# A change to a kernel

A Trainium2 kernel in raw Bass. Each change is traced through the code before it is run; then its result is given, and at the end why.

## The inputs

The reference program's inputs, by name, type and shape:

~~~text
L0_attn_x: float32 [4, 512, 512]
L0_attn_Wq: float32 [512, 512]
L0_attn_bq: float32 [512]
L0_attn_Wk: float32 [512, 512]
L0_attn_bk: float32 [512]
L0_attn_Wv: float32 [512, 512]
L0_attn_bv: float32 [512]
L0_attn_Wo: float32 [512, 512]
L0_attn_bo: float32 [512]
L0_ffn_SU_ug: float32 [512]
L0_ffn_SU_dp: float32 [2048]
L0_ffn_Wscale_ug: float32 [4096]
L0_ffn_Wscale_dp: float32 [512]
L0_ffn_W_up: float32 [2048, 512]
L0_ffn_W_gate: float32 [2048, 512]
L0_ffn_W_down: float32 [512, 2048]
L0_c: float32 [4, 512]
L0_wmod: float32 [512, 3072]
~~~

## The kernel

This version passes the check below. Parts that the changes do not touch are left out, as marked.

~~~python
from contextlib import ExitStack
import numpy as np
import concourse.bass as bass
from concourse import mybir
F32 = mybir.dt.float32
F32R = mybir.dt.float32r
ALU = mybir.AluOpType
ACT = mybir.ActivationFunctionType
AX = mybir.AxisListType
P = 128
B = 4
T = 512
H = 512
NT = T // P
KB = H // P
NH = 16
HS = H // NH
HG = P // HS
G = NH // HG
U = HG * NT
# ... lines 21 to 42 left out
def hadamard(n):
    h = np.ones((1, 1), np.float32)
    while h.shape[0] < n:
        h = np.block([[h, h], [h, -h]])
    return h.astype(np.float32)
def build_program(nc, a, stop=4):
    ctx = ExitStack()
    def sem(name):
        return ctx.enter_context(nc.semaphore(name))
    def dram(name, shape):
        return nc.dram_tensor(name, shape, F32, kind="Internal").ap()
    with ctx:
        out_gate_d = dram("out_gate_d", (B, H))
        attn_d = dram("attn_d", (B, G, P, T))
        ga_d = dram("ga_d", (B, 2 * H))
        x1_d = dram("x1_d", (B, NT, P, H))
        wd_d = dram("wd_d", (KB, P, INTER))
        def keep(name, shape, dt=F32):
            return ctx.enter_context(nc.sbuf_tensor(name, shape, dt))
        ident = keep("ident", [P, P])
        had = keep("had", [P, P], F32R)
        cols = keep("cols", [P, R_N])
        modc = keep("modc", [P, 4, KB, B])
        ffn_scale = keep("ffn_scale", [P, 2, IB])
        neg_half = keep("neg_half", [P, NT])
        bank = [ctx.enter_context(nc.psum_tensor(f"bank{i}", [P, 512], F32)) for i in range(8)]
        pair_w = [keep(f"pair_w_{part}", [P, KB, H], F32R) for part in ("hi", "lo")]
        pair_x = [keep(f"pair_x_{part}", [P, KB, T], F32R) for part in ("hi", "lo")]
        mod_acc_at = nc.sbuf_base
        mod_acc = keep("mod_acc", [P, H])
        tile_a = keep("tile_a", [P, 4, H])
        tile_b = keep("tile_b", [P, 4, H])
        arena_at = nc.sbuf_base
        arena = keep("arena", [P, 4 * NT, H])
# ... lines 77 to 83 stand in the diff
        if stop >= 3:
            h2_hi = keep("h2_hi", [P, KB, B * T], F32R)
            h2_lo = keep("h2_lo", [P, KB, B * T], F32R)
            raw_ug = keep("raw_ug", [P, 2, EB, H])
            raw_dn = keep("raw_dn", [P, KB, EB * P])
            wd_t_hi = keep("wd_t_hi", [P, H], F32R)
            tensors = dict(
                ident=ident, had=had, cols=cols, modc=modc, neg_half=neg_half, attn_d=attn_d, mod_acc=mod_acc,
# ... lines 92 to 105 stand in the diff
            return ctx.enter_context(nc.sbuf_tensor(name, shape, dt))
        w_hi, w_lo = ([t["pair_w"][part]] + [sb(f"w{n}_{name}", [P, KB, H], F32R) for n in "kv"]
                      for part, name in enumerate(("hi", "lo")))
        rope = [sb(f"rope_{n}", [P, T]) for n in ("cos", "sin")]
        xt = t["tile_a"]
        stats = sb("stats", [P, NT, 6])
        mean_var = sb("mean_var", [P, NT, 2])
        var_eps = sb("var_eps", [P, NT])
        rstd = sb("rstd", [P, NT])
        ht_f = sb("ht_f", [P, 2, T])
        ht = (t["pair_x"], t["pair_o"])
        qk_raw = sb("qk_raw", [P, 2, T])
        qk_swap = sb("qk_swap", [P, 2, T])
        qk_rot = sb("qk_rot", [P, 2, 2, T])
        bv_wide = sb("bv_wide", [P, H])
        v_sb = t["arena"][:, 2 * NT:4 * NT, :].rearrange("p (i t) n -> p i t n", i=2)
        probs = sb("probs", [P, HG, T])
        probs_t = [sb(f"probs_t{pair}", [P, HG, 2 * (pair + 1), 2 * P]) for pair in range(2)]
        neg_max = sb("neg_max", [P, 2, U])
        row_sum = sb("row_sum", [P, 2, U])
        row_inv = sb("row_inv", [P, U])
        inv_wide = sb("inv_wide", [P, NT, HG, HS])
        inv_t = sb("inv_t", [P, T])
        attn_out = sb("attn_out", [P, 2, T])
        rows = sb("rows", [P, P])
        had_raw = sb("had_raw", [P, P])
        silu_c = sb("silu_c", [P, KB, HS])
        mod_w = t["tile_b"]
        wdn = sb("wdn", [P, 2, INTER])
        wo_raw = mod_w
        gab = t["gab"]
        out_scale = gab[:, 2, :]
        ot_parts = ((w_hi[2], w_lo[2]), (w_hi[1], w_lo[1]), t["pair_o"], t["pair_w"])
        ot_raw = [t["tile_a"][:]] + [wdn[:, i, :].rearrange("p (k n) -> p k n", k=KB) for i in range(2)]
        wo_hi, wo_lo = t["pair_x"]
        mod_w01 = wdn[:].rearrange("p i (k n) -> p (i k) n", n=2 * H)
        s_bank, turn_bank, pr, vo = bank[0:HG], bank[HG:HG + 2], bank[6], bank[7]
        names = ("w_loaded0 w_loaded1 w_loaded2 head_loaded0 head_loaded1 tables_loaded w_split_hi w_split_lo v_split head_hi head_lo x_loaded stats_done aggr_done "
                 "vareps_done rstd_done normed pr_done qk_free v_free bv_loaded turned turn_free ht_hi_done ht_split swapped "
                 "sin_done cos_done rotated sc_done neg_max_done "
                 "exp_done masked av_done vo_free inv_done wide_done attn_stored0 attn_stored1 "
                 "ot_loaded0 ot_loaded1 ot_loaded2 ot_hi_done0 ot_hi_done1 ot_hi_done2 ot_hi_done3 "
                 "ot_split0 ot_split1 ot_split2 ot_split3 x0_loaded x1_loaded x2_loaded x_ready gab_loaded "
                 "o_free o_added x1_stored0 wo_loaded wo_hi_done wo_split out_scale_loaded gate_chain gates_ready "
                 "gates_stored ident_loaded rows_loaded scale_rows_loaded mod_loaded had_loaded cols_psum cols_done silu_done c_zero "
                 "mod_psum mod_rows modc_psum modc_done bias_scaled scale_done mod_added "
# ... lines 152 to 158 stand in the diff
                 raw_b[:, 1, :].rearrange("p (k n) -> p k n", k=KB))
        w_rest = (slice(P, H), slice(P, H), slice(0, H))
        x_by_batch = a["L0_attn_x"].rearrange("b (t p) h -> b p t h", p=P)
        GA, GB = slice(0, B), slice(3 * HS, 3 * HS + B)
        gate, gate_size = ht_f[:, 0, :], ht_f[:, 1, :]
        wd_rows = a["L0_ffn_W_down"].rearrange("(k p) n -> k p n", p=P)
        mod_rows_by_block = a["L0_wmod"].rearrange("(k p) (i n) -> k p i n", p=P, n=H)[:, :, 2:6, :]
        M = B * G
        NORM_AT = {(0, 1): (1, 0), (0, 2): (1, 1), (0, 3): (1, 2), (1, 0): (1, 3)}
        for nb in range(2, B):
            m0 = (nb - 1) * G
            NORM_AT.update({(m0 - 1, 2): (nb, 0), (m0 - 1, 3): (nb, 1), (m0, 0): (nb, 2), (m0, 2): (nb, 3)})
        MOD_AT = {(1, 3): 0, (2, 3): 1, (5, 3): 2, (6, 3): 3}
        def projections(m, q):
            if m == 0:
                return ((("k", 1, 0, 12), ("v", 0, 0, 12)), (("v", 1, 0, 12), ("v", 2, 0, 12)),
                        (("v", 3, 0, 12),), (("q", 2, 0, 12),))[q]
            if m == M - 1:
                return (("o", 3, 0, 9), ("o", 3, 9, 12), ("o", 4, 0, 12), ("o", 5, 0, 12))[q],
            last = {M - 3: (("q", M - 1), ("o", 0)), M - 2: (("o", 1), ("o", 2))}.get(m, (("v", m + 3), ("q", m + 2)))
            return (("k", m + 1, 0, 9), ("k", m + 1, 9, 12), last[0] + (0, 12), last[1] + (0, 12))[q],
        FLY_LEVELS, FLY_PIECES = 4, 4
        FLIES = FLY_LEVELS * FLY_PIECES
        FLY_AT = {}
        for k in range(KB):
            rounds = [(3 * k + i, q) for i in range(3) for q in range(NT) if (0, 2) <= (i, q) <= (2, 2)]
            for at in rounds:
                done = sum(len(pieces) for block, pieces in FLY_AT.values() if block == k)
# ... lines 187 to 191 left out
        PROJECTED = {use: i + 1 for i, use in enumerate(
# ... lines 193 to 199 left out
        def turn_uses():
            yield from (("norm", 0, kb) for kb in range(KB))
            for m in range(M):
                b, g = divmod(m, G)
                for q in range(NT):
                    u0 = m * U + q * HG
# ... lines 206 to 218 left out
            yield from (("probs", M * U - 2), ("probs", M * U - 1), ("inv", M - 1))
# ... lines 220 to 227 left out
        @block.sync
        def _(sp):
# ... lines 230 to 249 left out
            def load_ot(b):
                for i in range(2):
                    sp.wait_ge(s[f"attn_stored{i}"], 16 * (b + 1) * G // 2)
                sp.dma_start(ot_raw[b], t["attn_d"][b].rearrange("g p t -> p g t")).then_inc(s[f"ot_loaded{b}"], 16)
            def load_gates(b):
                sp.dma_start(gab[:, 2 * (b % 2):2 * (b % 2) + 2, :].rearrange("p i n -> p (i n)"),
                             t["ga_d"][b].partition_broadcast(P)).then_inc(s["gab_loaded"], 16)
# ... lines 257 to 265 left out
            for m in range(M):
                b, g = divmod(m, G)
# ... lines 268 to 275 left out
                if m == G:
# ... lines 277 to 297 left out
                if m == 13:
                    sp.wait_ge(s["ot_split0"], KB)
                    sp.dma_start(x_home(t, 2), x_by_batch[2]).then_inc(s["x2_loaded"], 16)
# ... lines 301 to 309 left out
            sp.wait_ge(s["o_added"], NT)
            sp.dma_start(t["x1_d"][0].rearrange("t p h -> p t h"), x_home(t, 0)).then_inc(s["x1_stored0"], 16)
            sp.wait_ge(s["x_ready"], NT)
            load_gates(2)
            sp.wait_ge(s["x1_stored0"], 16)
            sp.wait_ge(s["x2_loaded"], 16)
            sp.wait_ge(s["gab_loaded"], 16 * 3)
            sp.wait_ge(s["had_loaded"], 16)
        @block.tensor
        def _(pe):
            def project(kind, m, lo, hi):
                w, b = "qkvo".index(kind), m // G
                cs = slice(m % G * P, (m % G + 1) * P)
# ... lines 323 to 327 left out
                if lo == 0:
# ... lines 329 to 334 left out
                    elif (kind, m) == ("k", M - 1):
                        pe.wait_ge(s["o_free"], 1)
                    elif kind == "o" and m < 2:
                        pe.wait_ge(s["qk_free"], qk_freed("qk"[m], M - 1))
                    elif kind == "o" and m < 6:
                        pe.wait_ge(s["o_free"], m)
                    elif kind == "o":
                        pe.wait_ge(s["exp_done"], M * U)
# ... lines 343 to 360 left out
                for i in range(lo, hi):
# ... lines 362 to 364 left out
                    if kind == "v" and m and m % G == 0 and i % 3 == 0:
# ... lines 366 to 370 left out
                if hi == len(passes):
                    ins.then_inc(s["pr_done"], 1)
# ... lines 373 to 395 left out
            def scores(m, q):
                if m or q:
                    pe.wait_ge(s["exp_done"], m * U + q * HG)
# ... lines 399 to 405 left out
            def sums(m, pair):
# ... lines 407 to 409 left out
                pe.wait_ge(s["v_free"], (m // G + 1) * NT)
                pe.wait_ge(s["masked"], m * U + 2 * (pair + 1) * HG)
                for j in range(end + 1):
                    skip = P if j == end else 0
                    for h in range(HG):
                        hs = slice(h * HS, (h + 1) * HS)
                        ins = nc.tensor.matmul(vo[hs, 2 * pair * P + skip:2 * (pair + 1) * P], v_sb[:, m // G % 2, j, m % G * P + h * HS:m % G * P + (h + 1) * HS],
                                               probs_t[pair][:, h, j, skip:2 * P], start=j == 0, stop=j == end)
                ins.then_inc(s["av_done"], 1)
            def probs_transposes(uu):
                pe.wait_ge(s["exp_done"], uu + 1)
                out = turn_into("probs", uu)
                for j in range(uu % U // HG + 1):
# ... lines 423 to 450 left out
            for m in range(M):
                b, g = divmod(m, G)
                for q in range(NT):
                    u0 = m * U + q * HG
# ... lines 455 to 484 left out
            probs_transposes(M * U - 2)
            probs_transposes(M * U - 1)
# ... lines 487 to 491 left out
        @block.scalar
        def _(act):
# ... lines 494 to 524 left out
            def evac_qk(m, which):
                act.wait_ge(s["pr_done"], PROJECTED["qk"[which], m])
                if m:
                    act.wait_ge(s["rotated"], 2 * (m - 1) + which + 1)
                col = (R_BQ, R_BK)[which] + m % G
# ... lines 530 to 541 left out
            def evac_probs(uu):
                m, u = divmod(uu, U)
# ... lines 544 to 557 left out
            def exponent(uu):
                m, u = divmod(uu, U)
# ... lines 560 to 576 left out
            for m in range(M):
                b, g = divmod(m, G)
                for q in range(NT):
                    u0 = m * U + q * HG
# ... lines 581 to 603 left out
            for h in range(HG):
                evac_probs(M * U - HG + h)
            act.wait_ge(s["pr_done"], PROJECTED["k", M - 1])
            act.wait_ge(s["ot_loaded2"], 16)
            for kb in range(KB):
                if kb == 1:
                    evac_inv(M - 1)
                nc.scalar.activation(ot_parts[2][0][:, kb, :], ot_raw[2][:, kb, :], ACT.Copy).then_inc(s["ot_hi_done2"], 1)
        @block.vector
        def _(dve):
# ... lines 614 to 638 left out
            def split_norm(b, kb):
                if b >= 2 and kb == 0:
                    dve.wait_ge(s["pr_done"], PROJECTED["k", (b - 1) * G - 1])
# ... lines 642 to 657 left out
            def add_v_bias(n):
                dve.wait_ge(s["pr_done"], PROJECTED["v", n])
# ... lines 660 to 663 left out
            def inverse(m):
                dve.wait_ge(s["exp_done"], (m + 1) * U)
# ... lines 666 to 705 left out
            def split_wo_hi(kb):
                if kb == 0:
                    dve.wait_ge(s["wo_loaded"], 16)
                    dve.wait_ge(s["pr_done"], PROJECTED["k", 3 * G - 1])
                nc.vector.tensor_copy(wo_hi[:, kb, :], wo_raw[:, kb, :]).then_inc(s["wo_hi_done"], 1)
            def split_ot_hi(b, kb):
                if kb == 0:
                    dve.wait_ge(s["pr_done"], PROJECTED[("v", "k", "k", "q")[b], M - 1])
                    if b < B - 1:
                        dve.wait_ge(s[f"ot_loaded{b}"], 16)
                if b == B - 1:
                    dve.wait_ge(s["vo_free"], b * G + kb + 1)
                raw = ot_raw[b][:, kb, :] if b < B - 1 else attn_out[:, kb % 2, :]
                nc.vector.tensor_copy(ot_parts[b][0][:, kb, :], raw).then_inc(s[f"ot_hi_done{b}"], 1)
            def gate_output(i):
                dve.wait_ge(s["pr_done"], PROJECTED["o", i])
                if i == 0:
                    dve.wait_ge(s["gab_loaded"], 16 * 2)
                if i >= 2:
                    dve.wait_ge(s["o_added"], i - 1)
                out = s_bank[i - 6] if i >= 6 else pr
                nc.vector.tensor_tensor(ht_f[:, i % 2, :], out[:], gab[:, 2 * (i // NT), :], ALU.mult).then_inc(s["o_free"], 1)
            def add_output(i):
                dve.wait_ge(s["o_free"], i + 1)
                dve.wait_ge(s["x_ready"], i + 1)
                x = x_home(t, i // NT)[:, i % NT, :]
                nc.vector.tensor_tensor(x, x, ht_f[:, i % 2, :], ALU.add).then_inc(s["o_added"], 1)
# ... lines 733 to 776 left out
            for m in range(M):
                b, g = divmod(m, G)
                ahead = b < B - 1
                for q in range(NT):
                    u0 = m * U + q * HG
# ... lines 782 to 797 left out
                    if q == 1:
# ... lines 799 to 808 left out
                        if m == G + 1:
# ... lines 810 to 888 left out
        @block.gpsimd
        def _(pool):
# ... lines 891 to 918 left out
            def add_bias(i):
                pool.wait_ge(s[f"x{i // NT}_loaded"], 16)
                if i == 0:
                    pool.wait_ge(s["gab_loaded"], 16 * 2)
                x = x_home(t, i // NT)[:, i % NT, :]
                nc.gpsimd.tensor_tensor(x, x, gab[:, 2 * (i // NT) + 1, :], ALU.add).then_inc(s["x_ready"], 1)
            def mask(uu):
                u = uu % U
# ... lines 927 to 929 left out
                nc.gpsimd.affine_select(out=v, in_=v, compare_op=ALU.is_ge, fill=0.0, base=0,
                                        pattern=[[1, P]], channel_multiplier=-1).then_inc(s["masked"], 1)
# ... lines 932 to 955 left out
            for m in range(M):
                b, g = divmod(m, G)
                for q in range(NT):
                    u0 = m * U + q * HG
                    if (m, q) == (0, 1):
                        power(1)
                    if b < B - 2 and (g, q) == (2, 2):
                        power(b + 2)
                    if u0:
                        mask(u0 - 4)
                        mask(u0 - 3)
                    if m < M - 1:
                        (rope_cos, rope_add)[q % 2](m + 1, q // 2)
                    if u0:
                        mask(u0 - 2)
                        mask(u0 - 1)
                    if (m, q) in FLY_AT:
                        k, pieces = FLY_AT[m, q]
                        for i in pieces:
                            fly(k, i)
                    for kb in POOL_WO.get((m, q), ()):
                        split_wo_lo(kb)
                    for of, kb in POOL_OT.get((m, q), ()):
                        split_ot_lo(of, kb)
                    for i in POOL_X.get((m, q), ()):
                        add_bias(i)
            for h in range(HG):
                mask(M * U - HG + h)
# ... lines 984 to 989 stand in the diff
        for kb in range(KB):
            ins = nc.tensor.transpose(out[:, kb * P:(kb + 1) * P], t["raw_ug"][:, which, ib, kb * P:(kb + 1) * P],
                                      t["ident"][:])
    elif j % 2 == 0:
        ib = j // 2 - EB
        for ht in range(KB):
            ins = nc.tensor.transpose(out[:, ht * P:(ht + 1) * P], t["raw_dn"][:, ht, ib * P:(ib + 1) * P], t["ident"][:])
    else:
        for i, part in enumerate(wd_t):
            ins = nc.tensor.matmul(out[:], t["had"][:], part, start=i == 0, stop=i == 1)
    return ins
def weight_parts(wd_t, slot, j):
    if j < 2 * EB:
        which, ib = divmod(j, EB)
        return [w[:, which, :, ib * P:(ib + 1) * P] for w in slot[0:2]]
    if j % 2 == 0:
        return wd_t
    return [w[:, j // 2 - EB, :] for w in slot[2:4]]
def weight_source(j, out):
    return out[:].rearrange("p (k n) -> p k n", k=KB) if j < 2 * EB else out[:]
def slice_rows(a, t):
# ... lines 1011 to 1017 stand in the diff
            return ctx.enter_context(nc.sbuf_tensor(name, shape, dt))
        wo_hi, wo_lo = t["pair_x"]
        ot_parts = {2: t["pair_o"], 3: t["pair_w"]}
        wd_t = [t["wd_t_hi"][:], nc.alloc_sbuf_tensor_at("wd_t_lo", [P, H], F32R, offset=t["mod_acc_at"])[:]]
        gab = t["gab"]
        act_f = sb("act_f", [P, 2, T])
        gated = act_f
        z_at = nc.sbuf_base
        z_even = sb("z", [P, KB, T])[:]
        wdn1 = [nc.alloc_sbuf_tensor_at(f"wdn1_{part}", [P, EB, H], F32R, offset=z_at + i * EB * H * 4)
                for i, part in enumerate(("hi", "lo"))]
        table = sb("table", [P, NT])
        stats = sb("stats2", [P, NT, 6])
        mean_var = sb("mean_var2", [P, B, NT, 2])
        var_eps = sb("var_eps2", [P, B, NT])
        rstd = sb("rstd2", [P, B, NT])
        shift = sb("shift2", [P, B, NT])
        z = (z_even, t["arena"][:, 0:NT, :]) * 2
        z2 = (t["tile_b"][:], t["arena"][:, NT:2 * NT, :], t["tile_a"][:], t["arena"][:, NT:2 * NT, :])
        ACC_AT = (2, 3, 1, 0)
        def acc(b, tt):
            return t["arena"][:, ACC_AT[b] * NT + tt, :]
        def acc_of(b):
            return t["arena"][:, ACC_AT[b] * NT:(ACC_AT[b] + 1) * NT, :]
        slots = [t["slot0"], [w[:].rearrange("p a n -> p (a n)").rearrange("p (w k n) -> p w k n", w=2, k=KB)
                              for w in t["pair_w"]] + wdn1]
        act_hi, act_lo = (x[:].rearrange("p (a i) t -> p a i t", a=2) for x in t["pair_x"])
# ... lines 1045 to 1050 stand in the diff
        prep0_bank = bank[2:4] * 2 + bank[0:2] * 2
        g_bank, u_bank, prep_bank = bank[0:2], bank[2:4], bank[7]
        def y_place(i):
            n = i - B * NT
            if n < 0:
                return bank[4 + i % 2], i - 2
            return bank[4 + n % 3], i - 3 if n > 2 else (i - 2, i - 2, -1)[n]
        names = ("x3_loaded gab_loaded x_ready o_psum o_free o_added "
                 "stats_done aggr_done vareps_done rstd_done shift_done normed tr_psum tr_free "
                 "x1_stored1 x1_stored2 x1_stored3 fly1 fly2 h_psum hi_done h_free "
                 "modc_psum modc_chain ug0_loaded dn0_loaded prep0_psum prep0_hi prep0_lo "
                 "ug_loaded dn_loaded turned prep_psum prep_hi prep_lo g_psum u_psum silu_done "
# ... lines 1063 to 1069 stand in the diff
        fs = t["ffn_scale"]
        x_by_batch = a["L0_attn_x"].rearrange("b (t p) h -> b p t h", p=P)
        x1_by_batch = t["x1_d"].rearrange("b t p h -> b p t h")
        out_by_batch = a["out"].rearrange("b (t p) h -> b p t h", p=P)
        up_blocks, gate_blocks = (a[n].rearrange("(e j i) (k a c) -> e a i k j c", e=NE, i=SQ, k=KB, a=QD)
                                  for n in ("L0_ffn_W_up", "L0_ffn_W_gate"))
        down_blocks = t["wd_d"].rearrange("k (f i) (e g a c) -> e a g i k f c", i=SQ, e=NE, g=EB, a=QD)
        raw_ug = t["raw_ug"][:].rearrange("p w i n -> p w (i n)").rearrange("p w (k j c) -> p w k j c", k=KB, c=SQ)
        raw_dn = t["raw_dn"][:].rearrange("p k n -> p (k n)").rearrange("p (g k f c) -> p g k f c", g=EB, k=KB, c=SQ)
        JB = P // SQ
        def o_tile(i):
            return (i // NT - 2) * NT + i % NT
        def turn_source(j):
            if j < 2 * EB:
                which, ib = divmod(j, EB)
                return raw_ug[:, which, :, ib * JB:(ib + 1) * JB, :]
            return raw_dn[:, j // 2 - EB, :, :, :]
        def turn_number(e, j):
            return (e - 1) * 3 * EB + (j if j < 2 * EB else EB + j // 2)
        def is_turned(j):
            return j < 2 * EB or j % 2 == 0
        def step_source(e, j):
            if not is_turned(j):
                return prep_bank[:]
            out = turned[:, turn_number(e, j) % 2, :]
            return out.rearrange("p (k n) -> p k n", k=KB) if j < 2 * EB else out
        def steps_at(e, j):
            if e == LAST:
                return ()
            return ((), (), (0,), (1,), (2,), (3, 4), (5, 6), (7,))[j] if e == 0 else (j,)
        def order():
            for e in range(NE):
                for j in range(BE):
                    downs = []
                    if e == 0:
                        downs = {4: [0], 5: [1], 6: [2]}.get(j, [])
                    elif j % EB == 0:
                        downs.append(e * B + j // EB - 1)
                    if e == LAST and j == BE - EB:
                        downs = []
                    if e == LAST and j == BE - 1:
                        downs.append(NE * B - 2)
                    yield e, j, downs
# ... lines 1113 to 1118 stand in the diff
            sp.dma_start(x_home(t, 3), x_by_batch[3]).then_inc(s["x3_loaded"], 16)
            sp.dma_start(t["raw_ug"][:, 0, :, :], up_rows[0]).then_inc(s["ug0_loaded"], 16)
            sp.dma_start(t["raw_ug"][:, 1, :, :], gate_rows[0]).then_inc(s["ug0_loaded"], 16)
            sp.dma_start(t["raw_dn"][:], down_cols[0]).then_inc(s["dn0_loaded"], 16)
            def load(e):
                for which, blocks in enumerate((up_blocks, gate_blocks)):
                    for q in range(QD):
                        sp.dma_start(raw_ug[q * SQ:(q + 1) * SQ, which, :, :, :], blocks[e, q]).then_inc(s["ug_loaded"], 16)
            def load_down(e):
                for q in range(QD):
                    for g in range(EB):
                        sp.dma_start(raw_dn[q * SQ:(q + 1) * SQ, g, :, :, :], down_blocks[e, q, g]).then_inc(s["dn_loaded"], 16)
            for i in range(2 * NT, 4 * NT):
                b, tt = divmod(i, NT)
                if i == 14:
                    sp.wait_ge(s["prep0_psum"], 2 * EB)
                    load(1)
                sp.wait_ge(s["o_added"], o_tile(i) + 1)
                sp.dma_start(t["x1_d"][b, tt], x_home(t, b)[:, tt, :]).then_inc(s[f"x1_stored{b}"], 16)
            for b in range(2):
                sp.dma_start(out_gate[:, b, :], t["out_gate_d"][b].partition_broadcast(P)).then_inc(s[f"og_loaded{b}"], 16)
            for b in (2, 3):
                sp.wait_ge(s[f"x1_stored{b}"], 16 * NT)
            sp.wait_ge(s["prep0_psum"], WEIGHT_STEPS - 1)
            load_down(1)
            sp.wait_ge(s["h_psum"], 3 * KB)
            sp.dma_start(x1[0][:], x1_by_batch[0]).then_inc(s["x1_loaded0"], 16)
            for e in range(2, NE):
                sp.wait_ge(s["turned"], turn_number(e - 1, 2 * EB - 1) + 1)
                load(e)
                sp.wait_ge(s["turned"], turn_number(e, 0))
                load_down(e)
            sp.wait_ge(s["prep_lo"], LAST * WEIGHT_STEPS)
            sp.dma_start(x1[1][:], x1_by_batch[1]).then_inc(s["x1_loaded1"], 16)
            for b in range(1, B):
                sp.wait_ge(s["acc_based"], b * NT)
                if b + 1 < B:
                    sp.dma_start(x1[(b + 1) % 2][:], x1_by_batch[b + 1]).then_inc(s[f"x1_loaded{(b + 1) % 2}"], 16)
                sp.wait_ge(s["out_done"], b * NT)
                sp.dma_start(out_by_batch[b - 1], acc_of(b - 1)).then_inc(s["out_stored"], 16)
                if b + 1 < B:
                    sp.dma_start(out_gate[:, (b + 1) % 2, :], t["out_gate_d"][b + 1].partition_broadcast(P)).then_inc(
                        s[f"og_loaded{(b + 1) % 2}"], 16)
            for tt in range(NT):
                sp.wait_ge(s["out_done"], (B - 1) * NT + tt + 1)
                sp.dma_start(out_by_batch[B - 1][:, tt, :], acc(B - 1, tt)).then_inc(s["out_stored"], 16)
            sp.wait_ge(s["out_stored"], 16 * (B - 1 + NT))
        @block.tensor
        def _(pe):
            def output(i):
                b, tt = divmod(i, NT)
# ... lines 1170 to 1177 stand in the diff
                                               start=kb == 0 and part == 0, stop=kb == KB - 1 and part == 2)
                ins.then_inc(s["o_psum"], 1)
            def transposes(b):
                for kb in range(KB):
                    n = b * KB + kb
                    if n >= 2:
                        pe.wait_ge(s["tr_free"], n - 1)
                    if b in (1, 2) and kb < 2:
                        pe.wait_ge(s["h_free"], (b - 1) * KB + 2 + kb + 1)
                    for tt in range(NT):
                        if kb == 0:
                            pe.wait_ge(s["normed"], b * NT + tt + 1)
                        ins = nc.tensor.transpose(t_bank[n % 2][:, tt * P:(tt + 1) * P],
                                                  x_home(t, b)[:, tt, kb * P:(kb + 1) * P], t["ident"][:])
                    ins.then_inc(s["tr_psum"], 1)
            def hadamard_128(b):
                for kb in range(KB):
                    pe.wait_ge(s["fly2"], 2 * b + kb // 2 + 1)
                    if b:
                        pe.wait_ge(s["h_free"], (b - 1) * KB + kb + 1)
                    if b == 2 and kb >= 2:
                        pe.wait_ge(s["tr_free"], 3 * KB + kb + 1)
                    nc.tensor.matmul(h_bank[kb][:], t["had"][:].bitcast(F32), z[b][:, kb, :], start=True,
                                     stop=True).then_inc(s["h_psum"], 1)
            def weights(steps):
                for j in steps:
                    if j == 0:
# ... lines 1205 to 1215 left out
            def up_gate(e, j):
# ... lines 1217 to 1221 left out
                if e == 0 and j < EB:
                    pe.wait_ge(s["o_free"], 2 * NT - 1 + j)
# ... lines 1224 to 1275 left out
            output(15)
            for e, j, downs in order():
                if e and j == 0:
                    pe.wait_ge(s["prep_lo"], (e - 1) * WEIGHT_STEPS + 2 * EB)
                up_gate(e, j)
                if e == 0 and j < 2 * EB:
                    weights((2 * EB + j,))
                if (e, j) == (0, 0):
                    hadamard_128(1)
                if (e, j) == (0, 1):
                    transposes(2)
                if (e, j) == (0, 2):
                    transposes(3)
                    hadamard_128(2)
                if (e, j) == (0, 3):
                    hadamard_128(3)
                for step in steps_at(e, j):
                    prep(e + 1, step)
                for n_ in downs:
                    down(n_)
            down(NE * B - 1)
        @block.scalar
        def _(act):
            def weights(steps):
                for j in steps:
                    act.wait_ge(s["prep0_psum"], j + 1)
                    nc.scalar.activation(weight_parts(wd_t, t["slot0"], j)[0], weight_source(j, prep0_bank[j]),
# ... lines 1303 to 1308 stand in the diff
                    x = x_home(t, b)[:, tt, :]
                    nc.scalar.activation(x, x, ACT.Identity, bias=shift[:, b, tt:tt + 1],
                                         scale=rstd[:, b, tt:tt + 1]).then_inc(s["normed"], 1)
            def evacuate(b):
                if b == 0:
                    act.wait_ge(s["modc_chain"], 4)
                if b >= 2:
                    act.wait_ge(s["h_psum"], (b - 1) * KB)
                for kb in range(KB):
                    n = b * KB + kb
                    act.wait_ge(s["tr_psum"], n + 1)
                    nc.scalar.activation(z[b][:, kb, :], t_bank[n % 2][:], ACT.Identity,
                                         bias=t["modc"][:, 2, kb, b:b + 1],
                                         scale=t["modc"][:, 3, kb, b:b + 1]).then_inc(s["tr_free"], 1)
            def transform_hi(b):
                for kb in range(KB):
                    act.wait_ge(s["h_psum"], b * KB + kb + 1)
                    nc.scalar.activation(t["h2_hi"][:, kb, b * T:(b + 1) * T], h_bank[kb][:],
                                         ACT.Copy).then_inc(s["hi_done"], 1)
            normalize(0)
            evacuate(0)
            weights(range(EB))
            normalize(1)
            transform_hi(0)
            weights(range(EB, 2 * EB))
            evacuate(1)
            nc.scalar.activation(table[:], t["neg_half"][:], ACT.Silu)
            for e, j, _ in order():
                i = e * BE + j
                ib = j % EB
                if (e, j) == (0, 0):
                    act.wait_ge(s["o_added"], 2 * NT)
                wait_apart(act, s["act_passed"], (s["g_psum"], i + 1), (s["act_split"], i + 1))
                nc.scalar.activation(act_f[:, ib % 2, :], g_bank[ib % 2][:], ACT.Silu,
                                     scale=fs[:, 1, e * EB + ib:e * EB + ib + 1]).then_inc(s["silu_done"], 1)
                if (e, j) == (0, 0):
                    normalize(2)
                if e == 0 and j < 2 * EB:
                    weights((2 * EB + j,))
                if (e, j) == (0, 0):
                    transform_hi(1)
                if (e, j) == (0, 1):
                    evacuate(2)
                    normalize(3)
                if (e, j) == (0, 2):
                    evacuate(3)
                    transform_hi(2)
                if (e, j) == (0, 3):
                    transform_hi(3)
                for step in steps_at(e, j):
                    if is_turned(step):
                        act.wait_ge(s["turned"], turn_number(e + 1, step) + 1)
                    else:
                        act.wait_ge(s["prep_psum"], e * EB + step // 2 - EB + 1)
                    nc.scalar.activation(weight_parts(wd_t, slots[(e + 1) % 2], step)[0], step_source(e + 1, step),
                                         ACT.Copy).then_inc(s["prep_hi"], 1)
        @block.vector
        def _(dve):
            def gate_output(i):
                n = o_tile(i)
                dve.wait_ge(s["o_psum"], n + 1)
                if i == 12:
                    dve.wait_ge(s["gab_loaded"], 16)
                if n >= 2:
                    dve.wait_ge(s["o_added"], n - 1)
                nc.vector.tensor_tensor(gated[:, n % 2, :], o_bank[n % 2][:], gab[:, 2 * (i // NT - 2), :],
                                        ALU.mult).then_inc(s["o_free"], 1)
            def add_output(i):
                n = o_tile(i)
                dve.wait_ge(s["o_free"], n + 1)
                dve.wait_ge(s["x_ready"], n + 1)
                x = x_home(t, i // NT)[:, i % NT, :]
                nc.vector.tensor_tensor(x, x, gated[:, n % 2, :], ALU.add).then_inc(s["o_added"], 1)
            def row_stats(b, tt):
                if b >= 2:
                    dve.wait_ge(s["o_added"], o_tile(b * NT + tt) + 1)
                nc.vector.bn_stats(stats[:, tt, :], x_home(t, b)[:, tt, :]).then_inc(s["stats_done"], 1)
            def aggregate(b):
                dve.wait_ge(s["stats_done"], (b + 1) * NT)
                for tt in range(NT):
                    nc.vector.bn_aggr(mean_var[:, b, tt, :], stats[:, tt, :]).then_inc(s["aggr_done"], 1)
                dve.wait_ge(s["aggr_done"], (b + 1) * NT)
                nc.vector.tensor_scalar(var_eps[:, b, :], mean_var[:, b, :, 1], EPS, None, ALU.add).then_inc(s["vareps_done"], 1)
            def shift_of(b):
                dve.wait_ge(s["rstd_done"], b + 1)
                nc.vector.scalar_tensor_tensor(out=shift[:, b, :], in0=mean_var[:, b, :, 0], scalar=-1.0, in1=rstd[:, b, :],
                                               op0=ALU.mult, op1=ALU.mult).then_inc(s["shift_done"], 1)
            def modulation():
                dve.wait_ge(s["modc_psum"], 2)
                modc = t["modc"]
                to_shift, to_scale = (bk[:, 0:KB * B].rearrange("p (k b) -> p k b", k=KB) for bk in modc_bank)
# ... lines 1400 to 1415 left out
            def weights(steps):
                for j in steps:
                    dve.wait_ge(s["prep0_hi"], j + 1)
                    hi, lo = weight_parts(wd_t, t["slot0"], j)
# ... lines 1420 to 1472 left out
                        dve.wait_ge(s["out_done"], n - 1)
                    nc.vector.tensor_tensor(last_y[:, tt % 2, :], y_place(i)[0][:], out_gate[:, b % 2, :],
                                            ALU.mult).then_inc(s["acc_done"], 1)
                    dve.wait_ge(s["acc_done"], i + 1)
                    dve.wait_ge(s["acc_based"], n + 1)
                    nc.vector.tensor_tensor(acc(b, tt), last_y[:, tt % 2, :], acc(b, tt), ALU.add).then_inc(s["out_done"], 1)
            def close(n_):
                if n_ < LAST * B:
                    accumulate(n_)
                else:
                    finish(n_ - LAST * B)
            def turn(e, j):
                if j == 0:
                    dve.wait_ge(s["ug_loaded"], 16 * 2 * QD * e)
                if j == 2 * EB:
                    dve.wait_ge(s["dn_loaded"], 16 * QD * EB * e)
                n = turn_number(e, j)
                if n >= 2:
                    dve.wait_ge(s["prep_lo"], prep_number(n - 2) + 1)
                nc.vector.transpose(turned[:, n % 2, :], turn_source(j)).then_inc(s["turned"], 1)
            def prep_number(n):
                e, i = divmod(n, 3 * EB)
                return e * WEIGHT_STEPS + (i if i < 2 * EB else 2 * (i - EB))
            def evict_output(i):
                gate_output(i)
                add_output(i)
            def row_statistics(b):
# ... lines 1500 to 1505 stand in the diff
            shift_of(0)
            evict_output(9)
            row_statistics(1)
            evict_output(10)
            shift_of(1)
            butterfly(0)
            evict_output(11)
            weights(range(EB))
            evict_output(12)
            transform_lo(0)
            weights(range(EB, 2 * EB))
            evict_output(13)
            evict_output(14)
            butterfly(1)
            evict_output(15)
            row_statistics(2)
            shift_of(2)
            for e, j, downs in order():
                for step in steps_at(e, j):
                    if is_turned(step):
                        turn(e + 1, step)
                if (e, j) == (0, 4):
                    close(0)
                activations(e, j)
                if e == 0 and j < 2 * EB:
                    weights((2 * EB + j,))
                if (e, j) == (0, 0):
# ... lines 1533 to 1536 left out
                    butterfly(2)
                if (e, j) == (0, 2):
                    transform_lo(2)
                    butterfly(3)
                if (e, j) == (0, 3):
                    transform_lo(3)
                for n_ in downs:
                    if n_:
                        close(n_)
                for step in steps_at(e, j):
                    dve.wait_ge(s["prep_hi"], e * WEIGHT_STEPS + step + 1)
                    hi, lo = weight_parts(wd_t, slots[(e + 1) % 2], step)
                    nc.vector.tensor_tensor(lo, step_source(e + 1, step), hi.bitcast(F32),
                                            ALU.subtract).then_inc(s["prep_lo"], 1)
                if (e, j) >= (LAST - 1, BE - 1) and (e, j) != (LAST, BE - 1):
                    b, ib = divmod((j + 1) % BE, EB)
                    for tt in range(ib * NT // EB, (ib + 1) * NT // EB):
                        base(b, tt)
            close(NE * B - 1)
        @block.gpsimd
        def _(pool):
            def add_bias(i):
                if i == 12:
                    pool.wait_ge(s["x3_loaded"], 16)
                    pool.wait_ge(s["gab_loaded"], 16)
                x = x_home(t, i // NT)[:, i % NT, :]
                nc.gpsimd.tensor_tensor(x, x, gab[:, 2 * (i // NT - 2) + 1, :], ALU.add).then_inc(s["x_ready"], 1)
# ... lines 1564 to 1569 stand in the diff
            add_bias(11)
            power(1)
            for i in range(12, 16):
                add_bias(i)
            power(2)
            power(3)
_CONSTANTS = {
    "ident": np.eye(P, dtype=np.float32),
    "had": hadamard(P),
    "cos": rope_tables()[0],
    "sin": rope_tables()[1],
}
def kernel(**inputs):
    import concourse.bacc as _bacc
    from concourse.bass_utils import run_bass_kernel_spmd as _run
    nc = _bacc.Bacc("TRN2", target_bir_lowering=False, num_devices=1)
    arrays, aps = {}, {}
    for name, value in [*inputs.items(), *_CONSTANTS.items()]:
        value = np.ascontiguousarray(value)
        arrays[f"in_{name}"] = value
        aps[name] = nc.dram_tensor(f"in_{name}", value.shape, mybir.dt.from_np(value.dtype), kind="ExternalInput").ap()
    aps["out"] = nc.dram_tensor("out_0", (B, T, H), F32, kind="ExternalOutput").ap()
    build_program(nc, aps)
    return _run(nc, [arrays], core_ids=[0]).results[0]["out_0"]
~~~

## The check

Each version is built for the chip and then run in the instruction-level simulator with its race detector on. The run must end, and the outputs must be finite and agree with the reference within bounds. A version can fail by a data race, a semaphore race, a deadlock, NaN or inf, wrong values, a read of memory that it has not written, or a refusal by the build. The simulator fills memory that was never written with NaN and refuses most reads of bytes that still belong to an earlier tile. The race detector takes semaphore waits and drains, with what follows from them, as order. Queue order serves between TensorE's matmuls and transposes, except in the row-tile case below; on another engine it does not order a compute instruction's write after an earlier compute instruction's read, whatever the distance. It also counts as data races, when nothing orders them, two engines on one PSUM bank and 32-partition quadrant, reads included; two matmuls from different row tiles of one tiling mode into one bank and quadrant; and two Pool instructions in which different Q7 cores both read or both write the same 16 partitions, the cores being counted from each operand's start partition. A wait on an engine's compute instruction covers its earlier compute instructions. Most reads of SBUF or PSUM bytes last written under another tensor's name are refused, padding included.

## Change 1, to the kernel above

~~~diff
--- before.py
+++ after.py
@@ -77,7 +77,8 @@
         pair_o = [nc.alloc_sbuf_tensor_at(f"pair_o_{part}", [P, KB, T], F32R, offset=arena_at + i * KB * T * 4)
                   for i, part in enumerate(("hi", "lo"))]
         gab = keep("gab", [P, 4, H])
-        stage_attention(nc, a, sem, bank, dict(
+        block = ctx.enter_context(nc.Block())
+        attention, last_projection = stage_attention(nc, block, a, sem, bank, dict(
             ident=ident, had=had, cols=cols, modc=modc, ffn_scale=ffn_scale, neg_half=neg_half,
             mod_acc=mod_acc, attn_d=attn_d, wd_d=wd_d, out_gate_d=out_gate_d, tile_a=tile_a, tile_b=tile_b,
             pair_w=pair_w, pair_x=pair_x, arena=arena, pair_o=pair_o, gab=gab, ga_d=ga_d, x1_d=x1_d))
@@ -92,14 +93,15 @@
                 out_gate_d=out_gate_d, x1_d=x1_d, wd_d=wd_d, ffn_scale=ffn_scale, h2_hi=h2_hi, h2_lo=h2_lo,
                 tile_a=tile_a, tile_b=tile_b, pair_w=pair_w, pair_x=pair_x, raw_ug=raw_ug, raw_dn=raw_dn,
                 arena=arena, pair_o=pair_o, gab=gab, ga_d=ga_d,
-                mod_acc_at=mod_acc_at, wd_t_hi=wd_t_hi, slot0=slice_tiles(keep))
-            stage_tail(nc, a, sem, bank, tensors)
+                mod_acc_at=mod_acc_at, wd_t_hi=wd_t_hi, slot0=slice_tiles(keep), attention=attention,
+                last_projection=last_projection)
+            stage_tail(nc, block, a, sem, bank, tensors)
 def x_home(t, b):
     return (t["tile_b"][:], t["arena"][:, 2 * NT:3 * NT, :], t["tile_a"][:], t["arena"][:, 3 * NT:4 * NT, :])[b]
 def slice_tiles(alloc):
     return [alloc(f"w{kind}0_{part}", shape, F32R)
             for kind, shape in (("ug", [P, 2, KB, EB * P]), ("dn", [P, EB, H])) for part in ("hi", "lo")]
-def stage_attention(nc, a, sem, bank, t):
+def stage_attention(nc, block, a, sem, bank, t):
     ctx = ExitStack()
     with ctx:
         def sb(name, shape, dt=F32):
@@ -152,7 +154,6 @@
                  "wd_loaded wd_stored butterfly act_passed dve_passed pool_passed")
         s = {n: sem("b_" + n) for n in names.split()}
         mod01_loaded = [sem(f"b_mod01_loaded{kb}") for kb in range(KB)]
-        block = ctx.enter_context(nc.Block())
         swap_pairs = [j ^ 1 for j in range(32)]
         raw_b = probs_t[1][:].rearrange("p (i h) j n -> p i (h j n)", i=2)
         w_raw = (probs[:], raw_b[:, 0, :].rearrange("p (k n) -> p k n", k=KB),
@@ -984,6 +985,7 @@
             split_ot_lo(3, 2)
             for kb in range(KB):
                 split_ot_lo(2, kb)
+    return s, PROJECTED["o", 7]
 def weight_step(nc, t, wd_t, j, out):
     if j < 2 * EB:
         which, ib = divmod(j, EB)
@@ -1011,7 +1013,7 @@
     return (a["L0_ffn_W_up"].rearrange("(e i p) h -> e p i h", i=EB, p=P),
             a["L0_ffn_W_gate"].rearrange("(e i p) h -> e p i h", i=EB, p=P),
             t["wd_d"].rearrange("k p (e n) -> e p k n", n=EB * P))
-def stage_tail(nc, a, sem, bank, t):
+def stage_tail(nc, block, a, sem, bank, t):
     ctx = ExitStack()
     with ctx:
         def sb(name, shape, dt=F32):
@@ -1045,6 +1047,7 @@
         out_gate, last_y = (gab[:, 2 * i:2 * i + 2, :] for i in range(2))
         turned = t["tile_b"][:, 0:2, :]
         x1 = (t["tile_a"], t["tile_b"])
+        attention = t["attention"]
         o_bank, t_bank = bank[0:2], bank[6:8]
         h_bank = bank[4:8]
         modc_bank = bank[2:4]
@@ -1063,7 +1066,6 @@
                  "act_done act_hi_done act_split y_psum acc_done og_loaded0 og_loaded1 x1_loaded0 x1_loaded1 "
                  "acc_gated acc_based out_done out_stored act_passed")
         s = {n: sem("c_" + n) for n in names.split()}
-        block = ctx.enter_context(nc.Block())
         SB, CB = (slice(n * HS, n * HS + B) for n in (1, 2))
         BE = B * EB
         LAST = NE - 1
@@ -1113,6 +1115,12 @@
         @block.sync
         def _(sp):
             up_rows, gate_rows, down_cols = slice_rows(a, t)
+            sp.wait_ge(attention["o_added"], 2 * NT)
+            sp.wait_ge(attention["x_ready"], 2 * NT)
+            sp.wait_ge(attention["pr_done"], t["last_projection"])
+            sp.wait_ge(attention["ot_hi_done2"], KB)
+            sp.wait_ge(attention["ot_split2"], KB)
+            sp.wait_ge(attention["masked"], B * G * U)
             sp.dma_start(gab[:, 2:4, :].rearrange("p i n -> p (i n)"), t["ga_d"][3].partition_broadcast(P)).then_inc(
                 s["gab_loaded"], 16)
             sp.dma_start(t["x1_d"][1].rearrange("t p h -> p t h"), x_home(t, 1)).then_inc(s["x1_stored1"], 16)
@@ -1170,8 +1178,12 @@
                 hi, lo = ot_parts[b]
                 ts = slice(tt * P, (tt + 1) * P)
                 n = o_tile(i)
+                if n == 0:
+                    pe.wait_ge(attention["ot_split2"], KB)
                 if n >= 2:
                     pe.wait_ge(s["o_free"], n - 1)
+                else:
+                    pe.wait_ge(attention["o_free"], 2 * NT - 1 + n)
                 for kb in range(KB):
                     for part, (ot_, wo_) in enumerate(((hi, wo_hi), (lo, wo_hi), (hi, wo_lo))):
                         ins = nc.tensor.matmul(o_bank[n % 2][:], ot_[:, kb, ts], wo_[:, kb, :],
@@ -1303,6 +1315,8 @@
                                          ACT.Copy).then_inc(s["prep0_hi"], 1)
             def normalize(b):
                 act.wait_ge(s["shift_done"], b + 1)
+                if b == 0:
+                    act.wait_ge(attention["x1_stored0"], 16)
                 if b:
                     act.wait_ge(s[f"x1_stored{b}"], 16 if b == 1 else 16 * NT)
                 for tt in range(NT):
@@ -1500,6 +1514,8 @@
                 for tt in range(NT):
                     row_stats(b, tt)
                 aggregate(b)
+            dve.wait_ge(attention["ot_hi_done2"], KB)
+            dve.wait_ge(attention["ot_split2"], KB)
             modulation()
             row_statistics(0)
             evict_output(8)
@@ -1564,6 +1580,8 @@
             def power(b):
                 pool.wait_ge(s["vareps_done"], b + 1)
                 nc.gpsimd.tensor_tensor(rstd[:, b, :], var_eps[:, b, :], t["neg_half"][:], ALU.pow).then_inc(s["rstd_done"], 1)
+            pool.wait_ge(attention["x2_loaded"], 16)
+            pool.wait_ge(attention["gab_loaded"], 16 * 3)
             for i in range(8, 11):
                 add_bias(i)
             power(0)
~~~

### Trace

1. Hunks in order.
   - `build_program`: one `nc.Block()` is opened outside both stages, and `stage_attention` returns its semaphores and a count.
   - The tensors dict gains `attention` and `last_projection`, and both signatures take `block`.
   - Attention's own Block goes, and so does the tail's. The all-engine meeting point between the stages goes with them.
   - Attention returns `s, PROJECTED["o", 7]`.
   - Tail SP gains six waits, on `o_added`, `x_ready`, `pr_done`, `ot_hi_done2`, `ot_split2` and `masked`.
   - Tail PE `output` gains `ot_split2` at n = 0, and `o_free` >= 7 and 8 for n = 0 and 1.
   - ACT `normalize(0)` gains `x1_stored0`. DVE gains `ot_hi_done2` and `ot_split2`. Pool gains `x2_loaded` and `gab_loaded` >= 48.

2. Sizes. P=128, HS=32, HG=4, G=4, U=16, M=16. `ot_raw` views `wdn` rows as 4 × 512, so INTER=2048. The eight entries of `steps_at` give BE=8, EB=2, NE=8. Attention's `ctx` still frees its scratch before the tail allocates. The space is unchanged, but reuse is no longer fenced by a barrier.

3. Overlay, in KiB after `gab`.
   - Attention: the k and v weight parts at 0-32, rope at 32-36, small tiles, `ht_f` at about 36-40, the qk tiles to 56, `bv_wide` to 58, `probs` 58-66, `probs_t0` 66-74, `probs_t1` 74-90, the inverse tiles to 94.5, `attn_out` to 98.5, `wdn` about 100-116.
   - Tail: `h2_hi` 0-32, `h2_lo` 32-64, `raw_ug` 64-72, `raw_dn` 72-76, `wd_t_hi` 76-78, slot 0 at 78-102, `act_f` 102-106, `z` 106-114, then the statistics.

4. SP into `gab[:, 2:4]`. Batch 1's gates are read by `gate_output(4..7)` and `add_bias(4..7)`. `o_added` >= 8 and `x_ready` >= 8 finish both. The store of `x_home(1)` needs `add_output(7)`, which is the eighth `o_added`.

5. SP loads x3 into arena rows 12-15, which are `v_sb` half 1, read by `sums(15, ·)`. Does anything order those reads? `pr_done` at `PROJECTED["o", 7]` covers earlier PE work, since matmuls complete in program order. `ot_hi_done2` >= 4 also covers `evac_inv(15)`, hence the last inverse transposes. The place of `sums(15, 1)` relative to them is in left-out lines 487-491, so this is not fully confirmed. Nothing printed puts it last.

6. SP into `raw_ug` and `raw_dn`, over `probs`, `probs_t0` and the start of `probs_t1`. The Pool writers finish by `masked` >= 16·16 = 256. ACT's `evac_probs` writes precede its `ot_hi_done2` increments in program order. The PE readers are those of step 5 and `probs_transposes`. `wd_d` is read by `down_cols[0]`. Its stores read `wdn`, which SP itself refills with `ot_raw[1]` and `ot_raw[2]`; the wait on `wd_stored` is in left-out lines.

7. PE `output(8)`, bank 0. `gate_output(6)` read `s_bank[0]`, and its increment is the seventh `o_free`; the wait is 2·4-1+0 = 7. `output(9)` uses bank 1, read by `gate_output(7)`, and waits for 8. Both match. From n = 2 the tail's own `o_free` serves.

8. Operands of those matmuls. `ot_parts[2]` is `pair_o`: `hi` comes from ACT and `lo` from Pool. `ot_split2` >= 4 covers `lo`, and `hi` too if the Pool split follows it, whose body is left out. For `output(12)`, `pair_w` parts written on Pool precede `ot_split2` in its queue. Any written on DVE precede the tail's `o_free` that n = 4 waits for.

9. Other banks. Modulation and first weight steps use banks 2 and 3, formerly scores. Projections `o6` and `o7` already wait `exp_done` >= 256, so PE is past ACT's reads, and the DVE maxima precede the exponents. Banks 6 and 7: `transposes(0)` waits `normed`, which follows `shift_done` from the tail DVE, after all attention DVE work. Banks 4 and 5: the tail's `h_bank` waits `fly2`, which lies behind the same chain and behind ACT's `evac_inv(15)`.

10. `mod_acc` read by the tail PE: could the last addition be unfinished? The last `MOD_AT` slot is (6, 3). `exp_done` at 256 lies behind DVE maxima of m = 15, so later DVE instructions on that chain cover it.

11. ACT `normalize(0)` overwrites `tile_b` in place. The x1 store of batch 0 reads it, and `x1_stored0` >= 16 closes this. DVE's `bn_stats` reads are behind `shift_done`. `z` at 106-114 overlays `ot_raw[1]` and `ot_raw[2]`. ACT's read of the latter is `ot_hi_done2`, and Pool's are `ot_split2`, both waited by DVE before `shift_done` can rise.

12. DVE: `row_stats(b < 2)` has no wait on attention's additions. Does the same-engine read after write of `x_home` still have an order? For batch 0, `gate_output(5)` waited `o_added` >= 4. For batch 1, `add_output(7)` has no direct wait on DVE. Between them `aggregate(0)` waits `stats_done` >= 4, whose increments come from later DVE instructions and cover `add_output(7)`. `row_statistics(1)` comes after that. This closes the tightest DVE place.

13. DVE's first writes: statistics in the old `ot_raw[2]` bytes and `act_f` in `ot_raw[1]` bytes. The two new DVE waits cover ACT and Pool readers. DVE's own old reads of `wdn` row 0 are behind its waits on engines that consumed those parts.

14. Pool `add_bias(8)` touches `tile_a` and `gab[:, 0:2]`. Loads 0, 1 and 2 give 48, and the third is batch 2's. `x2_loaded` covers the tile. `power(0)` writes `rstd2` after `vareps_done` >= 1, behind DVE's waits. SP's last attention waits already reach the same counts, so no semaphore is mixed.

15. Deadlock? Every new wait names an attention count whose producer precedes the tail in its own queue: `o_free` 8, `o_added` 8, `masked` 256, `ot_split2` 4. No attention instruction waits on a tail semaphore. `x1_stored0` is issued in attention's SP part. No cycle appears.

16. One Block now receives two functions per engine. The Trainium skill does not say how the builder takes that, so no verdict rests on it. Names: each overlaid tail tile has a tail writer before its first read.

17. Weighing. Each reused region and bank traced has either a new wait or a chain through a later instruction. The riskiest new access is SP's x3 and `raw_ug` load over `v_sb` and the probability tiles. It is closed by `sp.wait_ge(attention["pr_done"], t["last_projection"])` together with `ot_hi_done2`, short of the unseen place of the last `sums`. The forecast is a pass, with a data race as the main alternative.

Verdict before the run: it passes the check (chance of passing: 75 in 100).

### Result

The version failed with a data race.

~~~text
RaceCondition: Single-core race (core 0)
READ(gab) without proper synchronization with prior op WRITE(gab) that updates b_gab_loaded to 48, but this READ only waited on b_gab_loaded >= 32. The prior op is SDMA packets on HWDGE queue of SP (qSPDynamicHW) engines 0,1,2,3,4,5,6,7,8,9,10,11,12,13,14,15 (#54 on engine 0).
Prior Instruction I-152 :  SP DMACopy wait:S[b_x_ready]>=4 out=[dt.float32@gab_set:[[2048, 128], [1, 1024]]] in=[dt.float32@ga_d_set+2048:[[0, 128], [1, 1024]]] queue=qSPDynamicHW mode=Copy oob_is_err=True cce_op=AluOpType.bypass single_packet=False ant_dge_precooked=True  update:S[b_gab_loaded]+=16
Current Instruction I-10400 : DVE TensorTensor wait:S[c_o_psum]>=1 out=[dt.float32@act_f_set:[[1024, 128], [1, 512]]] in=[dt.float32@bank0_set:[[512, 128], [1, 512]], dt.float32@gab_set:[[2048, 128], [1, 512]]] op=AluOpType.mult  update:S[c_o_free]++1
~~~

## Trying a fix

The prior write, I-152, is `load_gates(2)`: SP refills `gab[:, 0:2]` with batch 2's gates and raises `b_gab_loaded` to 48. The current read, I-10400, is the tail's `gate_output(8)` on DVE, which waits only for `c_o_psum` >= 1. DVE's last own wait on the load is 32, at attention's `gate_output(0)`. Removing attention's own `nc.Block()` removed the meeting behind SP's wait for 48. The change restored that count on Pool alone; `add_output(8)` inherits it through `x_ready`, but only after the multiply has read `gab`. DVE must itself reach 48 before `evict_output(8)`. Its new waits at the tail's start are one sufficient place. `gate_output(12)` already waits for its load, and `add_output(8)` gets `x2_loaded` through Pool, so neither needs another line.

~~~diff
--- before.py
+++ after.py
@@ -1517,4 +1517,5 @@
             dve.wait_ge(attention["ot_hi_done2"], KB)
             dve.wait_ge(attention["ot_split2"], KB)
+            dve.wait_ge(attention["gab_loaded"], 16 * 3)
             modulation()
             row_statistics(0)
~~~

The three gate loads total 48, so the wait covers the batch 2 load before DVE first reads it. SP issues that load after `o_added` >= 4 and `x_ready` >= 4, both produced within attention, so the wait closes no cycle. No storage is added. The remaining risk is another dependence that the removed meeting hid, chiefly the x3 load over `v_sb`, where the last `sums` stands in left-out lines. A pass is more likely than not. Chance of passing: 73 in 100.

The patched version passed the check.

The run confirms that DVE's wait for 48 closes the race under this check; it was not run on a chip. The patch cures the fault. It stands ahead of `row_statistics(0)`, which does not read `gab`, and of `modulation()`, whose body is partly left out, so DVE does not begin either until the load has landed. DVE did not need a wait on the load itself: a wait for the tail's `x_ready` >= 1 before the multiply would also have brought it the count, since Pool raises `x_ready` after its own wait for 48. The pass covers the remaining printed and left-out places only together, and proves no other new wait singly.

## Why change 1 failed

The rule is that a DMA's data may be read by an engine that has the full completion count behind it, by its own wait or through a wait on something that follows another engine's wait for that count; here DVE had neither. The Trainium skill's DMA page agrees: only the full completion count means that all data has landed.

The hazard is therefore real on a chip, which could multiply by batch 0's stale gates. The load needs only the first four `o_added` and `x_ready` counts, so it is likely issued well before the read, and a bad read may be rare (not run).

The trace in hindsight. Step 14 came closest. It noted that "`add_bias(8)` touches `tile_a` and `gab[:, 0:2]`", counted the load to 48, and closed on Pool's wait and on "SP's last attention waits already reach the same counts". Without the Block boundary, those waits order nothing for DVE until DVE itself waits on something that follows them.

Step 4 followed only `gab[:, 2:4]`. Step 7 took attention's `gate_output` for its bank reads, and steps 12 and 13 treated DVE's statistics and scratch. No step visited the `gab` operand of the tail's `gate_output(8)`.

Step 17's claim that each reused region traced was covered was thus false for DVE's read of `gab[:, 0:2]`. The `o_free` counts of 7 and 8 in step 7 recount correctly. The patched version passed with step 17's riskiest access, the x3 and `raw_ug` load, left as it was.

To carry over. When a Block boundary between stages is removed, list every DMA whose completion reached some later reader only through that boundary, whichever engines awaited it themselves, and check each later reader engine separately for that full count before its first read. A wait on Pool protects DVE only if DVE waits on something that follows it before reading.
